# A change to a kernel

A Trainium2 kernel in raw Bass. Each change is traced through the code before it is run; then its result is given, and at the end why.

## The kernel

This version passes the check below. Parts that the changes do not touch are left out, as marked.

~~~python
import itertools
from collections import namedtuple
from contextlib import ExitStack
import numpy as np
import concourse.bass as bass
from concourse import mybir
ALU = mybir.AluOpType
ACT = mybir.ActivationFunctionType
F32 = mybir.dt.float32
I32 = mybir.dt.int32
BF16 = mybir.dt.bfloat16
AX = mybir.AxisListType.X
T = 4096
NB, S = 16, 256
TW = 512
NT = T // TW
C = 8
NC = S // C
# ... lines 19 to 37 left out
CONSTS = [
    ("ident", 128), ("one", 128), ("mean", 128), ("blk", 128), ("hid", 16),
# ... lines 40 to 54 left out
def constants():
    p = np.arange(128)
    c = {}
    c["ident"] = np.eye(128)
# ... lines 59 to 92 left out
MU, AD, SU, MX, MN = ALU.mult, ALU.add, ALU.subtract, ALU.max, ALU.min
# ... lines 94 to 97 left out
    def up(self):
        self.n += 1
        return self.n
class Signal:
    def __init__(self, sem, base):
        self.sem, self.base = sem, base
# ... lines 104 to 106 left out
def program(nc, xT, early, wts, bia, con, m1, m2, m3, outT):
    with ExitStack() as ctx:
# ... lines 109 to 128 left out
        BIG = [sb(f"big{i}", [128, T]) for i in range(4)] + [KE[:, 0, :], KE[:, 1, :]]
# ... lines 130 to 133 left out
        MW = sb("mw", [128, 8192])
# ... lines 135 to 137 left out
        PS = ctx.enter_context(nc.psum_tensor("ps", [128, 8, 512], F32))
# ... lines 139 to 147 left out
        def K(n, a=0, b=None):
            if n in EAT:
                return W(n, a, b)
            o, w = CAT[n]
            return CO[:, o + a:o + (w if b is None else b)]
# ... lines 153 to 161 left out
        def mm(e, out, lhsT, rhs, start=True, stop=True):
            return e.matmul(out, lhsT, rhs, start=start, stop=stop)
        def tr(e, out, a):
            n = a.shape[0]
            return e.transpose(out, a, K("ident")[0:n, 0:n])
# ... lines 167 to 171 left out
        def tt(e, out, a, b, op):
            return e.tensor_tensor(out, a, b, op)
        def ts(e, out, a, s1, s2, op0, op1=None, **kw):
            if op1 is None:
                return e.tensor_scalar(out, a, s1, None, op0)
            return e.tensor_scalar(out, a, s1, s2, op0, op1, **kw)
        def stt(e, out, a, s, b, op0, op1):
            return e.scalar_tensor_tensor(out=out, in0=a, scalar=s, in1=b, op0=op0, op1=op1)
        def ttr(e, out, a, b, acc):
            return e.tensor_tensor_reduce(out, a, b, 1.0, 0.0, MU, AD, acc)
        def red(e, out, a, op=AD):
            return e.tensor_reduce(out, a, AX, op)
        def cp(e, out, a):
            return e.tensor_copy(out, a)
        def sl(t):
            return slice(t * TW, (t + 1) * TW)
        def outer(a, n, b, m):
            return (a.rearrange("p (x y) -> p x y", y=1).broadcast_to((128, n, m)),
                    b.rearrange("p (x y) -> p x y", x=1).broadcast_to((128, n, m)))
# ... lines 191 to 198 left out
        dv, gv = sems("dve_step pool_step")
# ... lines 200 to 211 left out
        VT, X, XN, XR, KB, EK, Q, U8 = BIG
# ... lines 213 to 220 left out
        def ln_pe(e, q):
            for s in range(NT + 2):
# ... lines 223 to 226 left out
                if s > 1:
                    t = s - 2
                    e.wait_ge(ln_rcp, NT * (q.i - 1) + t + 1)
                    for j in range(4):
                        p = mm(e, PS[:, 2 + t % 2, 128 * j:128 * j + 128],
                               rst(t)[:, j:j + 1].broadcast_to((128, 128)), K("ident"))
# ... lines 233 to 257 left out
        def ln_dve(e, q):
            for s in range(NT + 2):
# ... lines 260 to 262 left out
                if 0 < s <= NT:
# ... lines 264 to 267 left out
                    e.reciprocal(rst(t), rst(t)).then_inc(ln_rcp, 1)
                if s > 1:
# ... lines 270 to 274 left out
                    else:
                        stt(e, q.dst[:, sl(t)], x[:, sl(t)], B(q.g), PS[:, 2 + t % 2, :], MU, MU).then_inc(ln_norm, 1)
# ... lines 277 to 280 left out
        def first_norm_pe(e):
            for s in range(NT + 2):
# ... lines 283 to 287 left out
                if s > 1:
# ... lines 289 to 292 left out
                    for j in range(4):
                        mm(e, PS[:, 4 + t % 2, 128 * j:128 * j + 128], rst2(t)[:, 4 + j:5 + j].broadcast_to((128, 128)), K("ident"))
                    for j in range(4):
                        p = mm(e, PS[:, 2 + t % 2, 128 * j:128 * j + 128], rst2(t)[:, j:j + 1].broadcast_to((128, 128)), K("ident"))
# ... lines 297 to 324 left out
        def first_norm_dve(e, dn):
            e.memset(eps11, 1e-11).then_inc(n0_eps, 1)
            for s in range(NT + 2):
# ... lines 328 to 330 left out
                if 0 < s <= NT:
                    t = s - 1
                    e.wait_ge(n0_sqrt, 2 * t + 2)
                    e.reciprocal(rst2(t), rst2(t)).then_inc(n0_rcp, 1)
                if s > 1:
                    t = s - 2
                    e.wait_ge(n0_bc, t + 1)
                    stt(e, BIG[3][:, sl(t)], BIG[2][:, sl(t)], B("nw"), PS[:, 4 + t % 2, :], MU, MU).then_inc(n0_xr, 1)
# ... lines 339 to 344 left out
        def quant_scale_dve(e, dn):
            e.wait_ge(tq_ps, 1)
            ts(e, qs[:, 2:4], PS[:, 6, 0:2], 1.0 / 65536, 1e-5, MU, AD).then_inc(dv, 1); e.wait_ge(dv, dn.up())
            e.reciprocal(qs[:, 4:6], qs[:, 2:4]).then_inc(dv, 1); e.wait_ge(dv, dn.up())
# ... lines 349 to 373 left out
        def ffn_dve(e, t0, x0, bias, dst, a, b=None, tiles=range(NT)):
            for t in tiles:
                e.wait_ge(ff_o, t0 + t + 1)
                stt(e, dst[:, sl(t)], PS[:, 4 + t % 2, :], bias, a[:, sl(t)], AD, AD).then_inc(ff_fin, 1)
# ... lines 378 to 396 left out
        def kqv_act(e):
            for t in range(NT):
# ... lines 399 to 403 left out
                act(e, VT[:, sl(t)], PS[:, 4 + t % 2, :], ACT.Copy).then_inc(kq_vc.sem, 1)
        def kqv_dve(e, dn):
# ... lines 406 to 408 left out
            for s in range(NT + 1):
# ... lines 410 to 418 left out
                if s > 0:
                    t = s - 1
                    e.wait_ge(*kq_kexp(t + 1))
                    stt(e, KB[:, sl(t)], PS[:, t % 2, :], 0.0, TMP[:, t % 2, :], MX, AD).then_inc(kq_kphi.sem, 1)
                    e.wait_ge(*kq_qexp(t + 1))
                    stt(e, Q[:, sl(t)], PS[:, 2 + t % 2, :], 0.0, TMP[:, 2 + t % 2, :], MX, AD).then_inc(kq_qphi.sem, 1)
                    e.wait_ge(*kq_kphi(t + 1))
                    tt(e, KB[:, sl(t)].rearrange("p (c n) -> p c n", c=4), KB[:, sl(t)].rearrange("p (c n) -> p c n", c=4),
                       K("par").rearrange("p (c n) -> p c n", c=1).broadcast_to((128, 4, 128)), MU).then_inc(kq_par.sem, 1)
# ... lines 428 to 439 left out
        NBt, FT = bt(256).rearrange("p (c s) -> p c s", s=8), bt(64).rearrange("p (c s) -> p c s", s=8)
        VS, EKS, KAP, CN = bt(NC), bt(NC), bt(NC), bt(NC)
        E2, REP = bt(128).rearrange("p (k c s) -> p k c s", k=2, s=8), bt(128).rearrange("p (k c s) -> p k c s", k=2, s=8)
        T8 = bt(64).rearrange("p (c s) -> p c s", s=8)
        TX = 82
        TAB = bt(NC * TX).rearrange("p (c x) -> p c x", x=TX)
        GRM = BIG[7][:, 0:384]
        Q5, T5, E5 = (BIG[7][:, 512 * k:512 * k + 512].rearrange("p (c t s) -> p c t s", t=8, s=8) for k in (1, 2, 3))
        one8_ = K("oneh")
        d_tab = nc.dram_tensor("d_tab", (NC, 128, TX), F32).ap()
# ... lines 450 to 454 left out
        def cv(buf, c):
            return buf[:, 128 * c:128 * c + 128]
        def chunk_pe(e, c):
            if c:
                e.wait_ge(*tb_mask(c))
            mm(e, PS[:, 5, 0:128], cv(KB, c), cv(EK, c))
            mm(e, PS[:, 5, 128:256], cv(EK, c), cv(EK, c))
            mm(e, PS[:, 5, 256:384], cv(VT, c), cv(VT, c)).then_inc(tb_gram.sem, 1)
            if c:
                e.wait_ge(*tb_tokc(3 * c))
            mm(e, PS[:, 6, 0:128], cv(XR, c), W("wv"))
            mm(e, PS[:, 6, 128:192], cv(EK, c), K("fold"))
            mm(e, PS[:, 6, 192:193], cv(KB, c), K("one")[:, 0:1]).then_inc(tb_tok.sem, 1)
# ... lines 468 to 477 left out
        def first_pe(e):
            for g in range(NC + 2):
                for c in chunks(g)[:1]:
                    chunk_pe(e, c)
                if g < NC:
# ... lines 483 to 500 left out
        def first_act(e):
            for g in range(NC):
# ... lines 503 to 509 left out
        def own(ap, n):
            return ap.rearrange("p (c s) -> p c s", s=1).broadcast_to((128, 8, n))
        def rows_of(ap):
            return (ap.rearrange("p c (t s) -> p c t s", s=1).broadcast_to((128, 8, 8, 8)),
                    ap.rearrange("p c (t s) -> p c t s", t=1).broadcast_to((128, 8, 8, 8)))
        ncrep, vrep = REP[:, 0], REP[:, 1]
        one_ = one8_.rearrange("p (c s) -> p c s", c=1).broadcast_to((128, 8, 8))
# ... lines 517 to 521 left out
        def sums_of_dve(e, dn, g):
# ... lines 523 to 529 left out
            tt(e, E5, one8_.rearrange("p (c t s) -> p c t s", c=1, s=1).broadcast_to((128, 8, 8, 8)), rows_of(gvv)[1], MU).then_inc(dv, 1)
            e.wait_ge(dv, dn.up())
            tt(e, Q5, *rows_of(gk), MU).then_inc(dv, 1); dn.up()
        def spread_dve(e, dn, g):
            c8 = slice(8 * g, 8 * g + 8)
            gk, gg, gvv = grams(g)
            nB = NBt[:, c8, :]
            e.wait_ge(*tb_rep(g + 1))
            cp(e, REP.rearrange("p k c s -> p (k c s)"), PS[:, 7, 0:128]).then_inc(tb_e5.sem, 1); e.wait_ge(*tb_e5(g + 1))
            tt(e, nB, ncrep, own(KAP[:, c8], 8), MU).then_inc(dv, 1); dn.up()
            tt(e, FT, gk, vrep, MU).then_inc(dv, 1); e.wait_ge(dv, dn.up())
            stt(e, FT, nB, 64.0, FT, MU, AD).then_inc(dv, 1); e.wait_ge(dv, dn.up())
            tt(e, T5, rows_of(FT)[0], rows_of(nB)[1], MU).then_inc(dv, 1); dn.up()
        def squares_dve(e, dn, g):
            nB = NBt[:, 8 * g:8 * g + 8, :]
# ... lines 545 to 552 left out
            cp(e, TAB[:, 8 * g:8 * g + 8, 0:78:11], Q5.rearrange("p c t s -> p c (t s)")[:, :, 0:64:9]).then_inc(dv, 1); dn.up()
        def rest_dve(e, dn, g):
            c8 = slice(8 * g, 8 * g + 8)
            gk, gg, gvv = grams(g)
            nB, tab, t80 = NBt[:, c8, :], TAB[:, c8, :], rows80(g)
# ... lines 558 to 567 left out
            red(e, tab[:, :, 81], T8).then_inc(dv, 1); e.wait_ge(dv, dn.up())
            tt(e, T8, gvv, one_, MU).then_inc(dv, 1); e.wait_ge(dv, dn.up())
            red(e, tab[:, :, 80], T8).then_inc(tb_tab.sem, 1); e.wait_ge(*tb_tab(g + 1))
        def gram_dve(e, dn, c):
            e.wait_ge(*tb_gram(c + 1))
            tt(e, GRM.rearrange("p (k b s) -> p k b s", k=3, b=NB), PS[:, 5, 0:384].rearrange("p (k b s) -> p k b s", k=3, b=NB),
               K("hid").rearrange("p (k b s) -> p k b s", k=1, s=1).broadcast_to((128, 3, NB, C)), MU).then_inc(tb_mask.sem, 1)
            e.wait_ge(*tb_mask(c + 1))
            red(e, G3[:, :, c, :], GRM.rearrange("p (k b s) -> p k s b", k=3, b=NB)).then_inc(dv, 1); e.wait_ge(dv, dn.up())
        def first_dve(e, dn):
            for g in range(NC + 2):
# ... lines 579 to 593 left out
        def fin0_dve(e, t):
            e.wait_ge(*f0_o(t + 1))
            stt(e, X[:, sl(t)], PS[:, 3 + t % 2, :], B("f2b"), X[:, sl(t)], AD, AD).then_inc(f0_fin.sem, 1)
            e.wait_ge(*f0_fin(t + 1))
            tt(e, X[:, sl(t)], X[:, sl(t)], BIG[2][:, sl(t)], AD).then_inc(f0_sum.sem, 1)
        def tables_sp(e):
            for g in range(4):
                e.wait_ge(*tb_tab(g + 1))
                e.dma_start(d_tab[8 * g:8 * g + 8].rearrange("c p x -> p c x"), TAB[:, 8 * g:8 * g + 8, :]).then_inc(s_tw, 16)
        U = BIG[7]
        Mst = U[:, 0:1024].rearrange("p (a d) -> p a d", a=8)
        XMK = [U[:, 1024 + 512 * i:1536 + 512 * i] for i in range(2)]
        BASE = U[:, 2048:2304]
        RTB = 3
        free = 2048 + NE
        RT = [MW[:, free + 656 * i:free + 656 * i + 656].rearrange("p (j x) -> p j x", x=TX) for i in range(RTB)]
        SC = MW[:, free + 656 * RTB:]
        pT0, pT1, sqp = SC[:, 0:128], SC[:, 128:256], SC[:, 256:384]
        ex, Dall = SC[:, 384:480], SC[:, 480:576]
        ex3, D = (ap.rearrange("p (j x) -> p j x", x=12) for ap in (ex, Dall))
        vw, vwr, mk, mk2 = (TMP[:, 8, 128 * i:128 * i + 128] for i in range(4))
        EK4 = [BIG[2 + c // 16][:, 256 * (c % 16):256 * (c % 16) + 256].rearrange("p (k n) -> p k n", k=2) for c in range(NC)]
        st = small(40)
        zv, Pv, rR, rr, wown, wc, wcr = (st[:, i:i + 1] for i in range(1, 8))
        xyc = small(13)
        X2, YE, CE = xyc[:, 0:4], xyc[:, 4:9], xyc[:, 9:13]
        qv = CE[:, 2:3]
        x10, pv = st[:, 14:24], st[:, 24:32]
        C2 = small(16).rearrange("p (t x) -> p t x", x=2)
        one8r = small(8)
        rp8, Rc, Wst, tmp8 = small(8), small(8), small(8), small(8)
        heat_w, heat_x = K("colr", 0, 64).bitcast(BF16), K("colr", 0, 192).bitcast(BF16)
        corr = PS[:, 4, 0:256].rearrange("p (k n) -> p k n", k=2)
        ORDER = (0, 2, 4, 6, 1, 3, 5, 7)
        s_rt = [sem(f"d_rt{i}") for i in range(RTB)]
        s_ek = sem("d_ek")
        retire()
        sc_cross, sc_next, sc_p0, sc_p0e, sc_p1, sc_p2, sc_p3, sc_exp, sc_rc, sc_up, sc_sum = signals(
            "tensor", 31, 30, 31, 31, 31, 31, 31, 31, 32, 256, 124)
        sc_base, sc_sq, sc_w, sc_r, sc_rcc, sc_scl, sc_new = signals(
            "scalar", 30, 31, 256, 256, 31, 248, 124)
        sc_zero, = signals("gpsimd", 2)
        sc_vw, sc_wc, sc_xm, sc_ex, sc_rp, sc_vwr, sc_x, sc_z, sc_pT, sc_m, sc_last = signals(
            "vector", 32, 32, 31, 31, 32, 32, 256, 256, 62, 8, 32)
        def tok(c, a=0, b=128):
            return KE[:, :, 128 * c + a:128 * c + b]
        def cross_pe(e, c):
            if c > 1:
                e.wait_ge(*sc_xm(c - 1))
            mm(e, PS[:, 0, 0:256], cv(EK, c - 1), tok(c))
            mm(e, PS[:, 0, 256:512], K("one"), tok(c)).then_inc(sc_cross.sem, 1)
        def moved(a):
            return PS[:, (2, 3, 5, 6)[a // 2], 128 * (a % 2):128 * (a % 2) + 128]
        def rescale_pe(e, c):
            e.wait_ge(*sc_rp(c))
            mm(e, PS[:, 4, 256:264], K("rselA"), rp8).then_inc(sc_rc.sem, 1)
        def update_pe(e, c):
            if c > 1:
                e.wait_ge(*sc_new(4 * (c - 1)))
            e.wait_ge(*sc_vwr(c))
            if c == 1:
                e.wait_ge(s_ek, 16 * 32)
            for mean in range(2):
                for a in ORDER:
                    r32 = slice(32 * (a // 2), 32 * (a // 2) + 32)
                    if mean:
                        mm(e, moved(a), K("hm", 128 * (a % 2), 128 * (a % 2) + 128)[r32, :], wcr[r32, :].broadcast_to((32, 128)),
                           start=False, stop=(c == NC and a % 2 == 1)).then_inc(sc_up.sem, 1)
                    else:
                        mm(e, moved(a), EK4[c - 1][r32, a % 2, :], vwr[r32, :], start=(a % 2 == 0), stop=False)
        def sums_pe(e, c):
            for k in range(4):
                e.wait_ge(*sc_scl(8 * (c - 1) + 2 * k + 2))
                mm(e, PS[:, (2, 3, 5, 6)[k], 0:256], K("ident"), U[:, 256 * k:256 * k + 256], start=False, stop=True).then_inc(sc_sum.sem, 1)
        def heat_pe(e, n):
            for _ in range(n):
                mm(e, PS[:, 1, 128:512], heat_w, heat_x)
        def scan_pe(e):
            cross_pe(e, 1)
            for c in range(NC):
                if c:
                    e.wait_ge(*sc_vw(c))
                    e.wait_ge(*sc_xm(c))
                    mm(e, PS[:, 1, 0:128], vw, XMK[c % 2][:, 0:128], start=True, stop=False)
# ... lines 678 to 692 stand in the diff
                    update_pe(e, c)
                    sums_pe(e, c)
                if c + 2 < NC:
                    cross_pe(e, c + 2)
                if c and c + 1 < NC:
                    for a in range(8):
                        if a % 2 == 0:
                            e.wait_ge(*sc_new(4 * (c - 1) + a // 2 + 1))
                        p = mm(e, corr[:, :, 16 * a:16 * a + 16], Mst[:, a, :], tok(c + 1, 16 * a, 16 * a + 16), start=(a == 0), stop=(a == 7))
                        if a == 7:
                            p.then_inc(sc_next.sem, 1)
                        if a % 2:
                            heat_pe(e, 1 if a == 7 else 3)
            rescale_pe(e, NC)
            update_pe(e, NC)
        def scan_act(e):
            for c in range(NC):
                if c:
                    if c > 1:
                        e.wait_ge(*sc_next(c - 1))
                        act(e, BASE, PS[:, 4, 0:256], ACT.Copy).then_inc(sc_base.sem, 1)
                    e.wait_ge(*sc_pT(2 * c - 1))
                    act(e, sqp, pT0, ACT.Square).then_inc(sc_sq.sem, 1)
                    e.wait_ge(*sc_rc(c))
                    act(e, Rc, PS[:, 4, 256:264], ACT.Copy).then_inc(sc_rcc.sem, 1)
                    e.wait_ge(*sc_rcc(c))
                    for a in range(5):
                        scaled_act(e, a)
                for t in range(C):
                    e.wait_ge(*sc_z(8 * c + t + 1))
                    act(e, Wst[:, t:t + 1], zv, ACT.Sqrt, scale=-1.0, bias=YE[:, 1:2]).then_inc(sc_w.sem, 1)
                    e.wait_ge(*sc_x(8 * c + t + 1))
                    act(e, Pv, X2[:, 0:1], ACT.Sqrt, scale=Wst[:, t:t + 1], bias=CE[:, 0:1]).then_inc(sc_r.sem, 1)
                    if c and t < 3:
                        scaled_act(e, 5 + t)
                    elif c and t < 7:
                        k = t - 3
                        e.wait_ge(*sc_sum(4 * (c - 1) + k + 1))
                        act(e, U[:, 256 * k:256 * k + 256], PS[:, (2, 3, 5, 6)[k], 0:256], ACT.Copy).then_inc(sc_new.sem, 1)
        def scaled_act(e, a):
            act(e, Mst[:, a, :], Mst[:, a, :], ACT.Identity, scale=Rc[:, a:a + 1]).then_inc(sc_scl.sem, 1)
        def scan_pool(e):
            e.memset(BIG[2][:, :], 0.0).then_inc(sc_zero.sem, 1)
            e.memset(BIG[3][:, :], 0.0).then_inc(sc_zero.sem, 1)
        def scan_sp(e):
            e.wait_ge(s_tw, 64)
            e.wait_ge(stage_end, 3 * 3)
            for c in range(RTB):
                table_sp(e, c)
            for hh in range(2):
                e.wait_ge(*sc_zero(hh + 1))
                for b in range(NB):
                    q = slice(8 * b, 8 * b + 8)
                    e.dma_start(BIG[2 + hh][q, :].rearrange("p (c x) -> p c x", x=256)[:, :, 64 * (b % 4):64 * (b % 4) + 64],
                                EKT[q, 16 * hh:16 * hh + 16, :]).then_inc(s_ek, 16)
            for c in range(RTB, NC):
                e.wait_ge(*sc_last(c - RTB + 1))
                table_sp(e, c)
        def table_sp(e, c):
            e.dma_start(RT[c % RTB].rearrange("p j x -> p (j x)"),
                        d_tab[c].rearrange("(b s) x -> b (s x)", s=8).rearrange("b (o n) -> b o n", o=1).broadcast_to((NB, 8, 8 * TX))
                        ).then_inc(s_rt[c % RTB], 16)
        def state_dve(e, dn):
            e.memset(Mst, 0.0).then_inc(dv, 1); e.wait_ge(dv, dn.up())
            e.memset(SC[:, 384:576], 0.0).then_inc(dv, 1); e.wait_ge(dv, dn.up())
            e.memset(xyc, 0.0).then_inc(dv, 1); e.wait_ge(dv, dn.up())
            e.memset(CE[:, 0:1], 1e-5).then_inc(dv, 1); e.wait_ge(dv, dn.up())
        def moved_dve(e, c, a):
# ... lines 761 to 768 stand in the diff
            if c > 1:
                e.wait_ge(*sc_up(8 * (c - 1)))
# ... lines 771 to 828 stand in the diff
            stt(e, D[:, t, 10:11], D[:, t, 9:10], T_[:, t + 1, 80:81], D[:, t + 1, t:t + 1], MU, AD).then_inc(dv, 1)
            return dn.up()
        def start_dve(e, dn, T_, t):
# ... lines 832 to 838 stand in the diff
                    head_dve(e, dn, c)
                D0 = PS[:, 7, 0:96].rearrange("p (j x) -> p j x", x=12) if c else D
                tt(e, YE[:, 1:2], T_[:, 0, 80:81], D0[:, 0, 11:12], AD).then_inc(dv, 1); e.wait_ge(dv, dn.up())
                tt(e, zv, D0[:, 0, 8:9], YE[:, 1:2], MN).then_inc(sc_z.sem, 1)
                if c:
                    cp(e, Dall, PS[:, 7, 0:96]).then_inc(dv, 1); e.wait_ge(dv, dn.up())
                n_A = ahead_dve(e, dn, T_, 0)
                n_E = start_dve(e, dn, T_, 0)
                if c == 0:
# ... lines 848 to 861 stand in the diff
                    e.wait_ge(dv, n_E)
                    stt(e, YE[:, 0:4], X2, w_, CE, MU, AD).then_inc(dv, 1); n_Y = dn.up()
                    e.wait_ge(dv, n_D)
                    stt(e, D[:, t + 1:8, 11], D[:, t + 1:8, t], w_, D[:, t + 1:8, 11], MU, AD).then_inc(dv, 1); n_F = dn.up()
                    e.wait_ge(*sc_r(8 * c + t + 1))
                    e.wait_ge(dv, n_Y)
                    stt(e, zv, D[:, t + 1, 8:9], Pv, YE[:, 1:2], MU, MN).then_inc(sc_z.sem, 1)
                    if t + 2 < C:
                        n_A = ahead_dve(e, dn, T_, t + 1)
                    stt(e, CE[:, 0:3:2], YE[:, 0:5:4], 1e-5, YE[:, 2:3].broadcast_to((128, 2)), MU, AD).then_inc(dv, 1); n_E = dn.up()
# ... lines 872 to 878 stand in the diff
            for a in range(8):
                moved_dve(e, NC, a)
        retire()
        mo_turn, mo_fold, mo_out = signals("tensor", 8, 8, 16)
        mo_tcp, mo_fcp = signals("scalar", 8, 8)
        mo_add, = signals("vector", 16)
        X0, X1_ = BIG[1], BIG[0]
        NA = NB // 2
        def mo_pe(e):
            for s in range(NA + 2):
                if s < NA:
                    if s > 1:
                        e.wait_ge(*mo_tcp(s - 1))
                    tr(e, PS[:, s % 2, 0:128], Mst[:, s, :]).then_inc(mo_turn.sem, 1)
                if s > 1:
                    a = s - 2
                    e.wait_ge(*mo_fcp(a + 1))
                    if a > 1:
                        e.wait_ge(*mo_add(2 * (a - 1)))
                    for r in range(2):
                        h = slice(64 * r, 64 * r + 64)
                        mm(e, PS[:, 4 + 2 * (a % 2) + r, 0:256], TMP[h, 2 + a % 2, 0:128],
                           Q[h, :].rearrange("p (c b j) -> p b c j", b=NB, c=NC)[:, 2 * a + r]).then_inc(mo_out.sem, 1)
                if 0 < s <= NA:
                    a = s - 1
                    e.wait_ge(*mo_tcp(a + 1))
                    if a > 1:
                        e.wait_ge(*mo_fcp(a - 1))
                    mm(e, PS[:, 2 + a % 2, 0:128], TMP[:, a % 2, 0:128], W("wout")).then_inc(mo_fold.sem, 1)
        def mo_act(e):
            for s in range(NA + 1):
                if s < NA:
                    if s > 1:
                        e.wait_ge(*mo_fold(s - 1))
                    e.wait_ge(*mo_turn(s + 1))
                    act(e, TMP[:, s % 2, 0:128], PS[:, s % 2, 0:128], ACT.Copy).then_inc(mo_tcp.sem, 1)
                if s > 0:
                    a = s - 1
                    if a > 1:
                        e.wait_ge(*mo_out(2 * (a - 1)))
                    e.wait_ge(*mo_fold(a + 1))
                    act(e, TMP[:, 2 + a % 2, 0:128], PS[:, 2 + a % 2, 0:128], ACT.Copy).then_inc(mo_fcp.sem, 1)
        def mo_dve(e):
            for n in range(NB):
                e.wait_ge(*mo_out(n + 1))
                tt(e, X1_[:, n * S:(n + 1) * S].rearrange("p (c j) -> p c j", c=NC),
                   X0[:, :].rearrange("p (c b j) -> p b c j", b=NB, c=NC)[:, n],
                   PS[:, 4 + n % 4, 0:256].rearrange("p (c j) -> p c j", c=NC), AD).then_inc(mo_add.sem, 1)
        XG, XA, QF, KF = BIG[2], BIG[3], BIG[4], BIG[5]
        XN1 = BIG[1]
        gn_st, gn_ps, gn_var, gn_sd, gn_ab = sems("gn_stats gn_groups gn_var gn_dev gn_affine")
        gs, gs2, gsc = small(32), small(32), small(32)
        bst = TMP[:, 8, 0:96].rearrange("p (n x) -> p n x", x=6)
        agg = TMP[:, 8, 96:128].rearrange("p (n x) -> p n x", x=2)
        def gnorm_pe(e, i):
            e.wait_ge(gn_st, i + 1)
            mm(e, PS[:, 0, 0:32], K("g8"), gs).then_inc(gn_ps, 1)
        def gnorm_dev_act(e, i):
            e.wait_ge(gn_var, i + 1)
            act(e, gsc[:, 0:16], gsc[:, 0:16], ACT.Sqrt, bias=K("eps5")).then_inc(gn_sd, 1)
        def gnorm_rows_act(e, i, src, dst, rows):
            e.wait_ge(gn_ab, i + 1)
            for n in rows:
                act(e, dst[:, n * S:(n + 1) * S], src[:, n * S:(n + 1) * S], ACT.Identity,
                    scale=gsc[:, n:n + 1], bias=gsc[:, 16 + n:17 + n])
        def gnorm_rows_dve(e, dn, src, rows):
            for n in rows:
                e.bn_stats(bst[:, n, :], src[:, n * S:(n + 1) * S]).then_inc(dv, 1); k = dn.up()
                if n > rows[0]:
                    e.wait_ge(dv, k - 1 if n == rows[0] + 1 else k - 2)
                    e.bn_aggr(agg[:, n - 1, :], bst[:, n - 1, :]).then_inc(dv, 1); dn.up()
            e.wait_ge(dv, dn.n)
            e.bn_aggr(agg[:, rows[-1], :], bst[:, rows[-1], :]).then_inc(dv, 1); e.wait_ge(dv, dn.up())
        def gnorm_means_dve(e, dn, i):
            tt(e, gs[:, 16:32], agg[:, :, 0], agg[:, :, 0], MU).then_inc(dv, 1); e.wait_ge(dv, dn.up())
            tt(e, gs[:, 16:32], gs[:, 16:32], agg[:, :, 1], AD).then_inc(dv, 1); dn.up()
            cp(e, gs[:, 0:16], agg[:, :, 0]).then_inc(dv, 1); e.wait_ge(dv, dn.up())
            e.drain().then_inc(gn_st, 1)
        def gnorm_var_dve(e, dn, i):
            e.wait_ge(gn_ps, i + 1)
            cp(e, gs2, PS[:, 0, 0:32]).then_inc(dv, 1); e.wait_ge(dv, dn.up())
# ... lines 960 to 962 left out
        def gnorm_apply_dve(e, dn, i, src, dst, g_, b_):
            e.wait_ge(gn_sd, i + 1)
            e.reciprocal(gsc[:, 0:16], gsc[:, 0:16]).then_inc(dv, 1); e.wait_ge(dv, dn.up())
# ... lines 966 to 976 left out
        def qk_pe(e):
            for s in range(NU + 2):
# ... lines 979 to 983 left out
                if s > 1:
                    u = s - 2
                    e.wait_ge(*qk_rcp(u + 1))
                    for j in range(4):
                        p = mm(e, PS[:, 3 + u % 2, 128 * j:128 * j + 128], rst(u)[:, j:j + 1].broadcast_to((128, 128)), K("ident"))
# ... lines 989 to 1008 left out
        def qk_dve(e):
            for s in range(NU + 2):
                if s < NU:
                    e.wait_ge(*qk_sq(s + 1))
                    tt(e, (KF if s % 2 else QF)[:, sl(s // 2)].rearrange("p (a n) -> p a n", a=2),
                       PS[:, s % 3, :].rearrange("p (a n) -> p a n", a=2),
                       K("dk" if s % 2 else "dq").rearrange("p (a n) -> p a n", a=1).broadcast_to((128, 2, 256)),
                       MU).then_inc(qk_dec.sem, 1)
                if 0 < s <= NU:
# ... lines 1018 to 1021 left out
                    e.reciprocal(rst(u), rst(u)).then_inc(qk_rcp.sem, 1)
# ... lines 1023 to 1131 left out
        def ret_pool(e):
            for n in range(NB):
                i = n % 2
                for h in range(2):
# ... lines 1136 to 1138 left out
                    tt(e, VM[i][:, h], VTK[i][:, h, :].rearrange("p (r n) -> p r n", r=1).broadcast_to((128, 4, 128)),
# ... lines 1140 to 1145 left out
        def ret_add_dve(e, n):
            c0 = n * S
            e.wait_ge(*re_o(n + 1))
            stt(e, XA[:, c0:c0 + S], PS[:, 7, 0:256], B("ob1"), XN1[:, c0:c0 + S], AD, AD).then_inc(re_xa.sem, 1)
        def ret_dve(e):
            ret_sbd_dve(e, 0)
            for s in range(4 * NB):
                n, k, hh = s // 4, s % 4, s // 2
                for g in (2 * (s % 2), 2 * (s % 2) + 1):
# ... lines 1155 to 1157 left out
                    tt(e, S1[hh % 3][:, g, :].rearrange("p (r n) -> p r n", r=4), PS[:, g, :].rearrange("p (r n) -> p r n", r=4),
                       K("tri").rearrange("p (r n) -> p r n", r=1).broadcast_to((128, 4, 128)), MU).then_inc(re_sm.sem, 1)
# ... lines 1160 to 1167 left out
        def bc(ap, n):
            return ap.rearrange("p (b e) -> p b e", e=1).broadcast_to((128, 32, n))
        def b32(ap):
            return ap.rearrange("p (b e) -> p b e", b=1).broadcast_to((128, 32, 8))
# ... lines 1172 to 1176 left out
        def logits_dve(e, dn, i, n, bias, dst, bank=0):
            e.wait_ge(lg_ps, i)
            if bias is None:
                cp(e, dst[:, 0:32 * n], PS[:, bank, 0:32 * n]).then_inc(dv, 1); e.wait_ge(dv, dn.up())
            else:
                tt(e, r3(dst, n), r3(PS[:, bank, :], n),
                   bias.rearrange("p (b e) -> p b e", b=1).broadcast_to((128, 32, n)), AD).then_inc(dv, 1)
# ... lines 1184 to 1188 left out
        def softmax_dve(e, dn, i, n):
            lg, m, z = R[0], sm_m, sm_z
            red(e, m, r3(lg, n), MX).then_inc(dv, 1); e.wait_ge(dv, dn.up())
            tt(e, r3(lg, n), r3(lg, n), bc(m, n), SU).then_inc(sm_arg, 1)
            e.wait_ge(sm_exp, i)
            red(e, z, r3(lg, n)).then_inc(dv, 1); e.wait_ge(dv, dn.up())
            e.reciprocal(z, z).then_inc(dv, 1); e.wait_ge(dv, dn.up())
# ... lines 1196 to 1272 left out
        def count1_dve(e, dn):
# ... lines 1274 to 1293 left out
            red(e, ab, l3, MX).then_inc(dv, 1); e.wait_ge(dv, dn.up())
# ... lines 1295 to 1298 left out
        def weights1_dve(e, dn):
# ... lines 1300 to 1302 left out
            red(e, ab, l3).then_inc(dv, 1); e.wait_ge(dv, dn.up())
            e.reciprocal(ab, ab).then_inc(dv, 1); e.wait_ge(dv, dn.up())
# ... lines 1305 to 1310 left out
        def de_pe(e):
            wtok = r3(LG, 4)
            e.wait_ge(s_m1, 16)
            for g in range(2 * DU + 2):
                if g < 2 * DU:
                    u, j = g // 2, g % 2
                    x, t = u // NT, u % NT
                    if j == 0:
                        if u > 1:
                            e.wait_ge(*de_gcp(u - 1))
                        for k in range(4):
                            p = mm(e, PS[:, 6 + u % 2, 128 * k:128 * k + 128],
                                   wtok[:, 4 * t + k, x:x + 1].broadcast_to((128, 128)), K("ident"))
# ... lines 1324 to 1348 left out
        def de_dve(e):
            for u in range(DU):
# ... lines 1351 to 1354 left out
                stt(e, g_, PS[:, 4 + u % 2, :], B("eb2", x, x + 1), g_, AD, MU).then_inc(de_mul.sem, 1)
# ... lines 1356 to 1405 left out
        def prefix_dve(e, dn, i, out, tmp):
            e.wait_ge(tk_pre, i)
            cp(e, tmp, PS[:, 0, 256:512]).then_inc(dv, 1); e.wait_ge(dv, dn.up())
            x, y = tmp, out
            for sh in (1, 2, 4, 8, 16):
                cp(e, y[:, 0:8 * sh], x[:, 0:8 * sh]).then_inc(dv, 1); e.wait_ge(dv, dn.up())
# ... lines 1412 to 1431 left out
        def topk_dve(e, dn):
            cp(e, EYE8.rearrange("p (b e) -> p b e", e=8),
               K("ident")[0:8, 0:8].rearrange("p (b e) -> p b e", b=1).broadcast_to((8, 16, 8))).then_inc(tk_prob.sem, 1)
# ... lines 1435 to 1450 left out
        def spread_thr_pe(e):
            e.wait_ge(*tk_thr(59))
            mm(e, PS[:, 7, 0:8], thr[0:8, :].broadcast_to((8, 128)), K("ident")[0:8, 0:8]).then_inc(tk_rep.sem, 1)
        def chosen_dve(e, dn):
            e.wait_ge(*tk_rep(1))
            cp(e, thr8, PS[:, 7, 0:8]).then_inc(dv, 1); e.wait_ge(dv, dn.up())
# ... lines 1457 to 1466 left out
        def places_pool(e, gn):
# ... lines 1468 to 1471 left out
            for sh in (1, 2, 4, 8, 16):
                cp(e, k3(y)[:, :, 0:8 * sh], k3(x)[:, :, 0:8 * sh]).then_inc(gv, 1); gn.up()
# ... lines 1474 to 1482 left out
        def digits_dve(e, dn):
            e.wait_ge(*tk_pl(1))
            pi = HIT.bitcast(I32)
            cp(e, pi, PLC).then_inc(dv, 1); e.wait_ge(dv, dn.up())
            ts(e, PLC.bitcast(I32), pi, 4, None, ALU.arith_shift_right).then_inc(dv, 1); e.wait_ge(dv, dn.up())
            cp(e, PHI, PLC.bitcast(I32)).then_inc(dv, 1); e.wait_ge(dv, dn.up())
            ts(e, PLC.bitcast(I32), pi, 15, None, ALU.bitwise_and).then_inc(dv, 1); e.wait_ge(dv, dn.up())
            cp(e, PLO, PLC.bitcast(I32)).then_inc(dv, 1); e.wait_ge(dv, dn.up())
# ... lines 1491 to 1509 left out
        def list_dve(e):
            e.wait_ge(*tk_cp(2))
            for hh in range(2):
                for e4 in range(4):
                    q = slice(32 * e4, 32 * e4 + 32)
                    c = 32 * (4 * hh + e4)
                    stt(e, IDX[q, hh, :], LST[hh][q, c + 16:c + 32], 128.0, LST[hh][q, c:c + 16], MU, AD).then_inc(tk_ix.sem, 1)
# ... lines 1517 to 1583 left out
        def win_dve(e, dn):
            e.wait_ge(*tk_tc(1))
            e.wait_ge(*tk_bc(1))
            for s in range(32 + 3):
# ... lines 1588 to 1591 left out
                if s < 32:
# ... lines 1593 to 1596 left out
                    stt(e, sc_, PS[:, s % 3, 0:wk(s)], SCL, K("band") if s % 2 else K("band0"), MU, AD).then_inc(wn_arg.sem, 1)
                    e.wait_ge(*wn_arg(s + 1))
                    red(e, wm[:, s:s + 1], sc_, MX).then_inc(wn_sub.sem, 1)
                    e.wait_ge(*wn_sub(s + 1))
                    ts(e, wm[:, s:s + 1], wm[:, s:s + 1], -1.0, None, MU).then_inc(wn_neg.sem, 1)
                if 0 < s <= 32:
# ... lines 1603 to 1605 left out
                    e.reciprocal(wz[:, k:k + 1], wz[:, k:k + 1]).then_inc(wn_rz.sem, 1)
# ... lines 1607 to 1622 left out
        def kn_pe(e):
            for s in range(NT + 2):
                if s > 0:
# ... lines 1626 to 1629 left out
                    for j in range(nb):
                        p = mm(e, PS[:, u % 3, 128 * j:128 * j + m], rst(u)[0:m, j:j + 1].broadcast_to((m, 128)), K("ident")[0:m, 0:m])
# ... lines 1632 to 1657 left out
        def kn_dve(e, dn):
            for s in range(NT + 2):
                if s <= NT:
# ... lines 1661 to 1666 left out
                    e.reciprocal(r, r).then_inc(kn_rcp.sem, 1)
# ... lines 1668 to 1730 left out
        def mem_dve(e):
            for u in range(NT + 1):
                kn_, h2, df, n = mun(u)
                e.wait_ge(*me_pr(u + 1))
                stt(e, df, PS[:, 6 + u % 2, 0:n], B("memb"), TMP[:, u % 6, 0:n], AD, SU).then_inc(me_df.sem, 1)
# ... lines 1736 to 1768 left out
        def grad_dve(e, dn):
# ... lines 1770 to 1773 left out
            stt(e, wnew, W("memT"), gsx[:, 1:2], wnew, MU, AD).then_inc(gr_new.sem, 1)
# ... lines 1775 to 1834 left out
        def blank(r):
            return zeros.rearrange("p (r n) -> p r n", r=1).broadcast_to((128, r, 256))
# ... lines 1837 to 1955 left out
        def top1_dve(e, dn):
# ... lines 1957 to 1959 left out
            red(e, m, p3, MX).then_inc(dv, 1); e.wait_ge(dv, dn.up())
            tt(e, p3, p3, bc(m, 8), ALU.is_equal).then_inc(dv, 1); e.wait_ge(dv, dn.up())
            tt(e, p3, p3, K("desc").rearrange("p (b e) -> p b e", b=1).broadcast_to((128, 32, 8)), MU).then_inc(dv, 1)
            e.wait_ge(dv, dn.up())
            red(e, m, p3, MX).then_inc(dv, 1); e.wait_ge(dv, dn.up())
            tt(e, p3, p3, bc(m, 8), ALU.is_equal).then_inc(tk_in, 1); e.wait_ge(tk_in, 1)
            red(e, cnt8, R[0].rearrange("p (b e) -> p e b", e=8)).then_inc(t1_cnt.sem, 1)
            e.wait_ge(*t1_tot(1))
            ts(e, e1, PS[:, 1, 0:8], 127.0, None, AD).then_inc(dv, 1); e.wait_ge(dv, dn.up())
            cp(e, nt.bitcast(I32), e1).then_inc(dv, 1); e.wait_ge(dv, dn.up())
            ts(e, e1.bitcast(I32), nt.bitcast(I32), 7, None, ALU.arith_shift_right).then_inc(dv, 1); e.wait_ge(dv, dn.up())
            cp(e, nt, e1.bitcast(I32)).then_inc(dv, 1); e.wait_ge(dv, dn.up())
            cp(e, e1, nt).then_inc(dv, 1); e.wait_ge(dv, dn.up())
            x, y = e1, e2
            for sh in (1, 2, 4):
                cp(e, y[:, 0:sh], x[:, 0:sh]).then_inc(dv, 1); e.wait_ge(dv, dn.up())
# ... lines 1976 to 1983 left out
            red(e, m, r3(pre, 8)).then_inc(dv, 1); e.wait_ge(dv, dn.up())
            cp(e, IXP, m).then_inc(t1_ix.sem, 1)
            tt(e, oh, *outer(K("i40"), 40, x, 8), ALU.is_ge).then_inc(dv, 1); e.wait_ge(dv, dn.up())
            red(e, expf, oh).then_inc(dv, 1); e.wait_ge(dv, dn.up())
            ts(e, expf, expf, 7.0, None, MN).then_inc(dv, 1); e.wait_ge(dv, dn.up())
            cp(e, EXI, expf).then_inc(dv, 1); e.wait_ge(dv, dn.up())
# ... lines 1990 to 1992 left out
            tt(e, pr4, oh.rearrange("p i (j e) -> p i j e", j=1).broadcast_to((128, 40, 4, 8)),
               B("m3b1").rearrange("p (i e j) -> p i j e", i=1, e=8).broadcast_to((128, 40, 4, 8)), MU).then_inc(dv, 1)
            e.wait_ge(dv, dn.up())
            red(e, b1t, pr4).then_inc(dv, 1); e.wait_ge(dv, dn.up())
# ... lines 1997 to 2026 left out
        def qkv_dve(e):
            for t in range(NT):
                e.wait_ge(*l3_v(t + 1))
                tt(e, VF3[:, 4 * t:4 * t + 4, :], PS[:, 4 + t % 2, :].rearrange("p (b d) -> p b d", b=4),
                   B("bv3").rearrange("p (b d) -> p b d", b=1).broadcast_to((128, 4, 128)), AD).then_inc(l3_vc.sem, 1)
# ... lines 2032 to 2055 left out
        def energy_dve(e):
            e.wait_ge(*en_rt(NT))
            red(e, et[:, 0:1], esum).then_inc(en_sum.sem, 1)
# ... lines 2059 to 2061 left out
            stt(e, KF3[:, :], EN[:, :], et[:, 1:2], KF3[:, :], ALU.is_gt, MU)
# ... lines 2063 to 2109 left out
        def e3_pe(e):
            e.wait_ge(s_m3, 16)
            for s in range(NI + 2):
# ... lines 2113 to 2127 left out
                if s > 1:
# ... lines 2129 to 2133 left out
                    e.matmul(o, ohT[:, i:i + 1].broadcast_to((128, 128)), W("b2r"), start=True, stop=False)
# ... lines 2135 to 2155 left out
        def e3_dve(e):
            e.memset(BIG[1][:, 2048:4096], ONES).then_inc(e3_one.sem, 1)
            cp(e, IDB, K("ident"))
# ... lines 2159 to 2166 left out
            for s in range(NI + 2):
# ... lines 2168 to 2176 left out
                if s > 1:
                    i = s - 2
                    e.wait_ge(*e3_y(i + 1))
                    cp(e, tile(i), PS[:, 4 + i % 2, 0:128]).then_inc(e3_o.sem, 1)
# ... lines 2181 to 2190 left out
        def build_pool(e, gn, n):
            i = n % 2
            for j, src in ((0, QF3), (1, KF3)):
# ... lines 2194 to 2197 left out
                cp(e, pq[:, 0, :], x_).then_inc(gv, 1); e.wait_ge(gv, gn.up())
                tt(e, RES, x_, pq[:, 0, :], SU).then_inc(gv, 1); e.wait_ge(gv, gn.up())
                cp(e, pq[:, 1, :], RES).then_inc(gv, 1); e.wait_ge(gv, gn.up())
                tt(e, RES, RES, pq[:, 1, :], SU).then_inc(gv, 1); e.wait_ge(gv, gn.up())
                cp(e, pq[:, 2, :], RES).then_inc(at_parts.sem, 1); e.wait_ge(*at_parts(2 * n + j + 1))
# ... lines 2203 to 2238 left out
        def maxparts_pool(e, gn, n):
# ... lines 2240 to 2244 left out
            cp(e, MXB[i][:, :, 0, :], MX_[i]).then_inc(gv, 1); e.wait_ge(gv, gn.up())
            tt(e, MXR, MX_[i], MXB[i][:, :, 0, :], SU).then_inc(gv, 1); e.wait_ge(gv, gn.up())
            cp(e, MXB[i][:, :, 1, :], MXR).then_inc(gv, 1); e.wait_ge(gv, gn.up())
            tt(e, MXR, MXR, MXB[i][:, :, 1, :], SU).then_inc(gv, 1); e.wait_ge(gv, gn.up())
            cp(e, MXB[i][:, :, 2, :], MXR).then_inc(at_m3.sem, 1)
        def attend_pool(e, gn):
# ... lines 2251 to 2255 left out
            for n in range(NB):
# ... lines 2257 to 2261 left out
                cp(e, V32[i][:, :, :, 0:8], VF3[:, 2 * n:2 * n + 2, :].rearrange("p a (h d) -> p a h d", d=8)).then_inc(at_v.sem, 1)
# ... lines 2263 to 2310 left out
        def out_pe(e, n):
# ... lines 2312 to 2318 left out
            for a_ in range(2):
                p = mm(e, PS[:, 5, 128 * a_:128 * a_ + 128], YG[:, 2 * n + a_, :], K("ident"), start=False, stop=(a_ == 1))
# ... lines 2321 to 2360 left out
        def maxima_dve(e, n, h):
            i, m = n % 2, 16 * n + h
            e.wait_ge(*at_ms(m + 1))
            red(e, MX_[i][:, :, head(h)], PS[:, mbank(m), :].rearrange("p (h n) -> p h n", h=2), MX).then_inc(at_mx.sem, 1)
# ... lines 2365 to 2367 left out
        def sums_dve(e, n, hf):
            e.wait_ge(*at_t(2 * n + hf + 1))
            e.reciprocal(ZR[:, 16 * hf:16 * hf + 16].rearrange("p (x b) -> p x b", x=2),
                         TMP[:, hf, :].rearrange("p (x b d) -> p x b d", x=2, d=32)[:, :, :, 8]).then_inc(at_rz.sem, 1)
        def normed_dve(e, n, hf):
            e.wait_ge(*at_rz(3 * n + hf + 1))
            p = tt(e, CX.rearrange("p (b x d) -> p x b d", x=4, d=8)[:, 2 * hf:2 * hf + 2],
                   TMP[:, hf, :].rearrange("p (x b d) -> p x b d", x=2, d=32)[:, :, :, 0:8],
                   ZR[:, 16 * hf:16 * hf + 16].rearrange("p (x b d) -> p x b d", x=2, d=1).broadcast_to((128, 2, 8, 8)), MU)
# ... lines 2377 to 2383 left out
        def added_out_dve(e, n):
            c0 = n * S
            e.wait_ge(*at_o(n + 1))
            stt(e, X1_[:, c0:c0 + S], PS[:, 5, 0:256], B("bo3"), X1_[:, c0:c0 + S], AD, AD).then_inc(at_x.sem, 1)
# ... lines 2388 to 2685 left out
def kernel(**inp):
# ... lines 2687 to 2698 left out
    def row(a):
        return np.broadcast_to(a.reshape(1, -1), (128, a.size))
# ... lines 2701 to 2731 left out
    arrays = {
        "xT": f["L0_attn_x"].reshape(NB, NC, C, 128).transpose(3, 1, 0, 2).reshape(128, T),
# ... lines 2734 to 2748 left out
~~~

## The check

Each version is built for the chip and then run in the instruction-level simulator with its race detector on. The run must end, and the outputs must be finite and agree with the reference within bounds. A version can fail by a data race, a semaphore race, a deadlock, NaN or inf, wrong values, a read of memory that it has not written, or a refusal by the build. The simulator fills memory that was never written with NaN and refuses most reads of bytes that still belong to an earlier tile. The race detector takes semaphore waits and drains, with what follows from them, as order. Queue order serves between TensorE's matmuls and transposes, except in the row-tile case below; on another engine it does not order a compute instruction's write after an earlier compute instruction's read, whatever the distance. It also counts as data races, when nothing orders them, two engines on one PSUM bank and 32-partition quadrant, reads included; two matmuls from different row tiles of one tiling mode into one bank and quadrant; and two Pool instructions in which different Q7 cores both read or both write the same 16 partitions, the cores being counted from each operand's start partition. A wait on an engine's compute instruction covers its earlier compute instructions. Most reads of SBUF or PSUM bytes last written under another tensor's name are refused, padding included.

## Change 1, to the kernel above

~~~diff
--- before.py
+++ after.py
@@ -678,15 +678,17 @@
                     e.wait_ge(*sc_wc(c))
                     mm(e, PS[:, 1, 0:128], wc.broadcast_to((128, 128)), XMK[c % 2][:, 256:384], start=False, stop=True).then_inc(sc_p0.sem, 1)
                     mm(e, PS[:, 2, 256:384], vw, XMK[c % 2][:, 128:256], start=True, stop=False)
+                    mm(e, PS[:, 2, 256:384], wc.broadcast_to((128, 128)), XMK[c % 2][:, 384:512], start=False, stop=True).then_inc(sc_p0e.sem, 1)
+                    if c > 1:
+                        e.wait_ge(*sc_base(c - 1))
+                    rescale_pe(e, c)
                     e.wait_ge(*sc_pT(2 * c - 1))
                     mm(e, PS[:, 5, 0:128], pT0, cv(VT, c)).then_inc(sc_p1.sem, 1)
-                    mm(e, PS[:, 2, 256:384], wc.broadcast_to((128, 128)), XMK[c % 2][:, 384:512], start=False, stop=True).then_inc(sc_p0e.sem, 1)
+                    e.wait_ge(*sc_pT(2 * c))
+                    mm(e, PS[:, 6, 0:128], pT1, cv(VT, c)).then_inc(sc_p3.sem, 1)
                     mm(e, PS[:, 3, 257:258], pT0, K("one")[:, 0:1])
                     e.wait_ge(*sc_sq(c))
                     mm(e, PS[:, 3, 256:257], sqp, K("one")[:, 0:1]).then_inc(sc_p2.sem, 1)
-                    e.wait_ge(*sc_pT(2 * c))
-                    mm(e, PS[:, 6, 0:128], pT1, cv(VT, c)).then_inc(sc_p3.sem, 1)
-                    rescale_pe(e, c)
                     heat_pe(e, 2)
                     e.wait_ge(*sc_ex(c))
                     mm(e, PS[:, 7, 0:96], K("blk"), ex).then_inc(sc_exp.sem, 1)
@@ -761,8 +763,8 @@
             e.wait_ge(*sc_up(8 * (c - 1) + 4 + a // 2 + 1))
             e.wait_ge(*sc_new(4 * (c - 1)))
             stt(e, Mst[:, a, :], Mst[:, a, :], Rc[:, a:a + 1], moved(a), MU, AD).then_inc(sc_m.sem, 1)
-        def weights_dve(e, dn, c):
-            ttr(e, tmp8, Wst, one8_, wown).then_inc(dv, 1); e.wait_ge(dv, dn.up())
+        def weights_dve(e, dn, c, n_w):
+            e.wait_ge(dv, n_w)
             ts(e, vw, VTOK[:, c - 1, :], wown, None, MU).then_inc(sc_vw.sem, 1)
             tt(e, wc, wown, CN[:, c - 1:c], MU).then_inc(sc_wc.sem, 1)
         def scaled_dve(e, dn, c):
@@ -771,58 +773,73 @@
             ts(e, wcr, wc, rR, None, MU).then_inc(dv, 1); dn.up()
             e.wait_ge(*sc_vw(c))
             ts(e, vwr, vw, rR, None, MU).then_inc(sc_vwr.sem, 1)
-        def tail_dve(e, dn, c):
+        def root_dve(e, dn, c):
             e.wait_ge(*sc_r(8 * c))
-            e.reciprocal(rR, Pv).then_inc(dv, 1); e.wait_ge(dv, dn.up())
+            e.reciprocal(rR, Pv).then_inc(dv, 1)
+            return dn.up()
+        def spans_dve(e, c, n_r):
+            e.wait_ge(dv, n_r)
             if c > 1:
                 e.wait_ge(*sc_rc(c - 1))
             ts(e, rp8, K("pairm"), rR, None, MU).then_inc(sc_rp.sem, 1)
-            tt(e, rr, rR, rR, MU).then_inc(dv, 1); dn.up()
         def added_dve(e, c, k, dst, src, done):
             e.wait_ge(*done(c))
             if c == 1:
                 cp(e, dst, src).then_inc(sc_pT.sem, 1)
             else:
-                e.wait_ge(*sc_base(c - 1))
+                if k == 0:
+                    e.wait_ge(*sc_base(c - 1))
                 tt(e, dst, BASE[:, 128 * k:128 * k + 128], src, AD).then_inc(sc_pT.sem, 1)
         def head_dve(e, dn, c):
-            tail_dve(e, dn, c)
-            ts(e, one8r, one8_, rR, 2.0, MU, MU).then_inc(dv, 1); e.wait_ge(dv, dn.up())
-            tt(e, qv, qv, rr, MU).then_inc(dv, 1); e.wait_ge(dv, dn.up())
-            ts(e, CE[:, 0:1], qv, 1e-5, None, AD).then_inc(dv, 1); dn.up()
+            T_ = RT[c % RTB]
+            e.wait_ge(s_rt[c % RTB], 16 * (c // RTB) + 16)
+            cp(e, C2[:, :, 0], T_[:, :, 81]).then_inc(dv, 1); dn.up()
+            n_r = root_dve(e, dn, c)
+            n_C = pairs_dve(e, dn, T_)
+            spans_dve(e, c, n_r)
             added_dve(e, c, 0, pT0, PS[:, 1, 0:128], sc_p0)
+            owns_dve(e, dn, T_, n_C)
+            added_dve(e, c, 1, pT1, PS[:, 2, 256:384], sc_p0e)
+            tt(e, rr, rR, rR, MU).then_inc(dv, 1); n_rr = dn.up()
+            ts(e, one8r, one8_, rR, 2.0, MU, MU).then_inc(dv, 1); dn.up()
             scaled_dve(e, dn, c)
-            pairs_dve(e, dn, c)
             e.wait_ge(*sc_p1(c))
             tt(e, mk.rearrange("p (b s) -> p b s", b=NB), PS[:, 5, 0:128].rearrange("p (b s) -> p b s", b=NB),
                K("hid").rearrange("p (b s) -> p b s", s=1).broadcast_to((128, NB, C)), MU).then_inc(dv, 1); n_m = dn.up()
-            added_dve(e, c, 1, pT1, PS[:, 2, 256:384], sc_p0e)
+            e.wait_ge(*sc_p3(c))
+            e.tensor_tensor_reduce(mk2, PS[:, 6, 0:128], K("ident"), 1.0 / 8192, 0.0, MU, AD, x10[:, 9:10]).then_inc(dv, 1); dn.up()
             e.wait_ge(dv, n_m)
-            red(e, pv, mk.rearrange("p (b s) -> p s b", b=NB)).then_inc(dv, 1); e.wait_ge(dv, dn.up())
+            red(e, pv, mk.rearrange("p (b s) -> p s b", b=NB)).then_inc(dv, 1); n_p = dn.up()
+            e.wait_ge(dv, n_rr)
+            tt(e, qv, qv, rr, MU).then_inc(dv, 1); n_q = dn.up()
+            e.wait_ge(*sc_p2(c))
+            tt(e, rr, rr, PS[:, 3, 256:257], MU).then_inc(dv, 1); n_s = dn.up()
+            e.wait_ge(dv, n_p)
             tt(e, x10[:, 0:8], G3[:, 0, c, :], pv, MU).then_inc(dv, 1); n_L = dn.up()
             ttr(e, tmp8, pv, one8_, x10[:, 8:9]).then_inc(dv, 1); dn.up()
             e.wait_ge(dv, n_L)
-            e.wait_ge(*sc_p2(c))
-            stt(e, x10[:, 0:8], NBt[:, c, :], PS[:, 3, 257:258], x10[:, 0:8], MU, AD).then_inc(dv, 1); dn.up()
-            e.wait_ge(*sc_p3(c))
-            e.tensor_tensor_reduce(mk2, PS[:, 6, 0:128], K("ident"), 1.0 / 8192, 0.0, MU, AD, x10[:, 9:10]).then_inc(dv, 1); dn.up()
-            tt(e, rr, rr, PS[:, 3, 256:257], MU).then_inc(dv, 1); e.wait_ge(dv, dn.up())
-            ts(e, ex3[:, :, 11], one8_, rr, None, MU).then_inc(dv, 1); e.wait_ge(dv, dn.up())
+            stt(e, x10[:, 0:8], NBt[:, c, :], PS[:, 3, 257:258], x10[:, 0:8], MU, AD).then_inc(dv, 1); n_x = dn.up()
+            e.wait_ge(dv, n_s)
+            ts(e, ex3[:, :, 11], one8_, rr, None, MU).then_inc(dv, 1); n_f = dn.up()
+            e.wait_ge(dv, n_f)
             tt(e, ex3[:, :, 0:10], *outer(one8r, 8, x10, 10), MU).then_inc(sc_ex.sem, 1)
+            e.wait_ge(dv, n_q)
+            ts(e, CE[:, 0:1], qv, 1e-5, None, AD).then_inc(dv, 1); n_c = dn.up()
             if c + 1 < NC:
                 cross_dve(e, c + 1)
+            e.wait_ge(dv, n_c)
             e.wait_ge(*sc_exp(c))
         def cross_dve(e, c):
             e.wait_ge(*sc_cross(c))
             tt(e, XMK[c % 2].rearrange("p (k n) -> p k n", k=4), PS[:, 0, :].rearrange("p (k n) -> p k n", k=4),
                K("blk").rearrange("p (k n) -> p k n", k=1).broadcast_to((128, 4, 128)), MU).then_inc(sc_xm.sem, 1)
-        def pairs_dve(e, dn, c):
-            T_ = RT[c % RTB]
-            e.wait_ge(s_rt[c % RTB], 16 * (c // RTB) + 16)
-            cp(e, C2[:, :, 0], T_[:, :, 81]).then_inc(dv, 1); dn.up()
-            tt(e, C2[:, 0:7, 1], T_[:, 1:8, 80], T_[:, 0:7, 81], MU).then_inc(dv, 1); e.wait_ge(dv, dn.up())
+        def pairs_dve(e, dn, T_):
+            tt(e, C2[:, 0:7, 1], T_[:, 1:8, 80], T_[:, 0:7, 81], MU).then_inc(dv, 1)
+            return dn.up()
+        def owns_dve(e, dn, T_, n_C):
+            e.wait_ge(dv, n_C)
             tt(e, C2[:, 0:7, 1], C2[:, 0:7, 1], T_[:, 1:8, :].rearrange("p j x -> p (j x)")[:, 0:6 * (TX + 11) + 1:TX + 11], AD).then_inc(dv, 1)
-            e.wait_ge(dv, dn.up())
+            dn.up()
         def twice(ap):
             return ap.rearrange("p (r x) -> p r x", x=2) if ap.shape[1] == 4 else ap.rearrange("p (r x) -> p r x", r=1).broadcast_to((128, 2, 2))
         def ahead_dve(e, dn, T_, t):
@@ -832,7 +849,11 @@
             stt(e, CE[:, 1:2], CE[:, 0:1], T_[:, t + 1, 80:81], D[:, t + 1, 11:12], MU, AD).then_inc(dv, 1)
             return dn.up()
         def scan_dve(e, dn):
-            pairs_dve(e, dn, 0)
+            e.wait_ge(s_rt[0], 16)
+            cp(e, C2[:, :, 0], RT[0][:, :, 81]).then_inc(dv, 1); dn.up()
+            n_C = pairs_dve(e, dn, RT[0])
+            owns_dve(e, dn, RT[0], n_C)
+            e.wait_ge(dv, dn.n)
             for c in range(NC):
                 T_ = RT[c % RTB]
                 if c:
@@ -848,14 +869,17 @@
                     cross_dve(e, 1)
                 for t in range(C):
                     w_ = Wst[:, t:t + 1]
-                    e.wait_ge(*sc_w(8 * c + t + 1))
-                    e.wait_ge(dv, n_A)
                     if t == C - 1:
+                        e.wait_ge(*sc_w(8 * c + t + 1))
+                        ttr(e, tmp8, Wst, one8_, wown).then_inc(dv, 1); n_w = dn.up()
+                        e.wait_ge(dv, n_A)
                         stt(e, X2[:, 0:1], C2[:, t, 0:1], w_, D[:, t, 9:10], MU, AD).then_inc(sc_x.sem, 1)
-                        weights_dve(e, dn, c + 1)
+                        weights_dve(e, dn, c + 1, n_w)
                         e.wait_ge(*sc_x(8 * c + t + 1))
                         stt(e, qv, X2[:, 0:1], w_, qv, MU, AD).then_inc(sc_last.sem, 1)
                         break
+                    e.wait_ge(*sc_w(8 * c + t + 1))
+                    e.wait_ge(dv, n_A)
                     stt(e, twice(X2), twice(C2[:, t, 0:2]), w_, twice(D[:, t, 9:11]), MU, AD).then_inc(sc_x.sem, 1)
                     stt(e, D[:, t + 1:8, t:10], T_[:, t + 1:8, 11 * t:10 * t + 10], w_, D[:, t + 1:8, t:10], MU, AD).then_inc(dv, 1); n_D = dn.up()
                     e.wait_ge(*sc_x(8 * c + t + 1))
@@ -872,7 +896,8 @@
                     if t + 2 < C:
                         e.wait_ge(dv, n_E)
                         n_E = start_dve(e, dn, T_, t + 1)
-            tail_dve(e, dn, NC)
+            n_r = root_dve(e, dn, NC)
+            spans_dve(e, NC, n_r)
             scaled_dve(e, dn, NC)
             e.wait_ge(*sc_rc(NC))
             cp(e, Rc, PS[:, 4, 256:264]).then_inc(dv, 1); e.wait_ge(dv, dn.up())
~~~

### Trace

1. Hunks in order.
   - scan_pe: the second p0e matmul (bank 2) moves up, a wait on `sc_base(c - 1)` is added and `rescale_pe` (bank 4) moves ahead of the pT waits, and p3 (bank 6) moves ahead of p2 (bank 3).
   - weights_dve: the `ttr` into `wown` is replaced by a wait on `n_w`.
   - tail_dve is split into root_dve (`rR`) and spans_dve (`rp8`), and `rr` moves into head_dve.
   - added_dve: the base wait is kept for k == 0 only.
   - head_dve is reordered, with named ticks n_r, n_C, n_rr, n_m, n_p, n_q, n_s, n_x, n_f, n_c. It touches `C2`, `rr`, `qv`, `CE`, `x10`, `pv`, `mk`, `mk2` and `ex3`.
   - pairs_dve is split into pairs_dve and owns_dve.
   - scan_dve: new start code, `ttr` into `wown` at t = 7, and root_dve plus spans_dve at the end.

2. Can the new PE order deadlock? At c = 1, PE issues p0 and p0e, then waits in `rescale_pe` on `sc_rp(1)`. DVE gives that in spans_dve, after `sc_r(8)` and n_r, before any wait on a PE result of this chunk. DVE's k = 0 add needs p0 and its k = 1 add needs p0e, both issued already. PE then gets `sc_pT(1)` and `sc_pT(2)`. ACT gives `sc_sq` after `sc_pT(2*c - 1)`. DVE's waits on p1, p3 and p2 follow PE's new order. For c = 2 the base wait needs `sc_next(1)`, issued by PE at the end of trip 1. At c = 31 the count is `sc_base(30)`, the last of 30. No cycle appears.

3. Does the earlier rescale collide in bank 4? It writes `PS[:, 4, 256:264]` while ACT reads `PS[:, 4, 0:256]` into BASE. `e.wait_ge(*sc_base(c - 1))` stands before it, and ACT's earlier `Rc` copy of trip c-1 lies before that instruction. The start flag clears the bank's has_written bits but not its data, as the Trainium skill's PSUM page says. The corr group starts again with `start=(a == 0)`, after `sc_new(4 * (c - 1) + 1)`, which follows ACT's `Rc` copy. Bank 4 is in order.

4. Do the other banks overlap with readers? DVE reads bank 1 for pT0, while `heat_pe(e, 2)` writes bank 1 only after `sc_pT(2*c)`. Bank 2 is next written in `update_pe`, after `sc_ex(c)`, which comes after both adds. Banks 5, 6 and 3 are next written there too; DVE's read of `PS[:, 3, 256:257]` and of `PS[:, 3, 257:258]` both precede `sc_ex`. ACT's copies out of banks 2, 3, 5 and 6 in trip c-1 precede `sc_w(8*(c-1)+8)`, which DVE waits on before `vw`. These are ordered.

5. BASE and pT: the k = 1 add drops its base wait, but the k = 0 call stands earlier on the same queue and holds it. ACT's next BASE write needs `sc_next(c)`, which PE issues after waiting on `sc_pT(2*c)`. pT1's old reader is p3 of trip c-1, which DVE waited on. That holds for pT0 through p2 as well.

6. C2 and `rR`: the copy into `C2[:, :, 0]` overwrites what t = 7 read in `stt(e, X2[:, 0:1], C2[:, t, 0:1], ...)`; DVE waits `sc_x(8*c + t + 1)` afterwards, so that read has finished. owns_dve waits n_C before its in-place add. `rR` is read by spans_dve after n_r. `wc` in scaled_dve was written before the reciprocal, so the n_r wait covers it.

7. Now `rr`, a single column `st[:, 4]` since `rr` is the fourth name of range(1, 8). Its accesses in head_dve at c = 1 run:
   - `tt(e, rr, rR, rR, MU)` gives n_rr.
   - `e.wait_ge(dv, n_rr)`, then `tt(e, qv, qv, rr, MU)` reads `rr` and gives n_q.
   - `e.wait_ge(*sc_p2(c))`, then `tt(e, rr, rr, PS[:, 3, 256:257], MU)` writes `rr` and gives n_s.
   
   Is the qv read finished before that write? The only wait between them is on sc_p2, a PE tick.

8. What does `sc_p2(1)` imply? PE raises it after `sc_sq(1)`, `sc_pT(2)`, p1 and p3. The latest DVE instruction reached through that chain is the pT1 add, which stands before even the `rr` square. The qv multiply is issued much later, after `sc_p1`, `sc_p3`, n_m and the `pv` reduction. So sc_p2 can be met with the qv multiply still in flight. n_q itself is waited on only before `ts(e, CE[:, 0:1], qv, ...)`, and n_p is waited on after the `rr` write, besides being older than n_q.

9. Does Vector queue order rescue it? The check states that on an engine other than TensorE queue order does not order a write after an earlier read, at any distance. The removed line was `tt(e, qv, qv, rr, MU).then_inc(dv, 1); e.wait_ge(dv, dn.up())`, which gave this order before. Its wait went with the reordering. The pair is therefore unordered in every trip c = 1 to 31: a write-after-read race on `rr`. The order in silicon probably keeps the value, as qv reads one element per partition first, so the values would stay right.

10. Remaining places. `ex3[:, :, 11]` reads `rr` after n_s. The outer product reads `one8r`, `x10[:, 0:10]` and is held by n_f, which follows n_x, n_s and the reductions. `CE[:, 0:1]` reads qv after n_q. `pv` is rewritten only next trip, behind many waits. `wown` is read after n_w, and `ttr` into `tmp8` at t = 7 follows waits that cover the earlier `tmp8` write. The final root_dve and spans_dve keep the n_r wait and `sc_rc(31)`. No second fault is found here.

11. Weighing: no deadlock, bank conflict or wrong value was found. The one fault is the unguarded overwrite of `rr` by the product with `PS[:, 3, 256:257]` right after the qv multiply reads it. It rests on no particular schedule, since nothing at all orders the pair. The race detector is expected to report it at the first chunk, c = 1.

Verdict before the run: it fails with a data race (chance of passing: 4 in 100).

### Result

The version passed the check. It also gave the right result on a Trainium2 chip.

## Why change 1 passed

A near version failed with a data race:

~~~text
PsumBankConflict: PSUM bank conflict (core 0): PE WRITE(ps) and the earlier Activation READ(ps) both use PSUM bank 4, partitions 0-31, and nothing orders them: the earlier instruction is Activation instruction #225 and engine PE is only synchronized with Activation instructions through #224.
Prior Instruction I-12774 : ACT Activation wait:S[tensor_1]>=9 out=[dt.float32@big7_set+2048:[[4096, 128], [1, 256]]] in=[dt.float32@ps_set+2048:[[4096, 128], [1, 256]], 0, 1, 0] func=ActivationFunctionType.Copy  update:S[scalar_8]++1
[cut]
~~~

From that version to this one:

~~~diff
--- before.py
+++ after.py
@@ -680,4 +680,6 @@
                     mm(e, PS[:, 2, 256:384], vw, XMK[c % 2][:, 128:256], start=True, stop=False)
                     mm(e, PS[:, 2, 256:384], wc.broadcast_to((128, 128)), XMK[c % 2][:, 384:512], start=False, stop=True).then_inc(sc_p0e.sem, 1)
+                    if c > 1:
+                        e.wait_ge(*sc_base(c - 1))
                     rescale_pe(e, c)
                     e.wait_ge(*sc_pT(2 * c - 1))
~~~

The riskiest move is `rescale_pe` ahead of the pT waits. Its matmul writes `PS[:, 4, 256:264]`, in the bank from which ACT copies `PS[:, 4, 0:256]` into `BASE`.

In the old order PE first waited on `sc_pT(2 * c)`. DVE gave that only after `sc_base(c - 1)`, so the copy was covered. Moved up, `rescale_pe` itself waits only on `sc_rp(c)`. That reaches back through `rR` to `sc_r(8 * c)`, ACT's last square root of the previous trip, and the `BASE` copy is ACT's next instruction. This fits the message: PE is synchronized through #224, and #225 is the copy reading `ps_set+2048` (bank 4) into `big7_set+2048`. The PE instruction is not named, but the printed code leaves only the `rescale_pe` matmul: it is the first PE write to bank 4 after `sc_next(c - 1)`, and the later `corr` writes stand behind the `sc_pT` waits, which cover the copy.

The added `e.wait_ge(*sc_base(c - 1))` under `if c > 1:` closes it; at c = 1 no `BASE` copy exists. The deciding rule comes from the check and the message: two engines on one bank and quadrant must be ordered, disjoint columns or not. The PSUM page of the Trainium skill says such overlap raises an error on trn2. The near version was not run on a chip here.

The trace in hindsight. Steps 9 and 11 went wrong in their verdict; steps 7 and 8 only list the accesses and waits, and do so correctly. The trace took `tt(e, qv, qv, rr, MU)` followed by `tt(e, rr, rr, PS[:, 3, 256:257], MU)` as an almost certain report, at 4 chances in 100 of passing. Its reading of the waits is right: `sc_p2` does not cover the multiply, and n_q is waited on only later. The stated check rule would make this a race, yet the run reported none, and nothing printed explains the silence. The writer also reads `rr` in place; a detector keeping only the latest read per engine would miss the pair, but that is a guess, not run.

For the chip, the VectorE page of the Trainium skill says that the next op does not start until the pipe empties, but also that an op that is not held starts earlier, so the page alone does not settle this pair. The right result on the chip agrees with step 9's "probably keeps the value", though its reason was thin.

Step 3 reached the real danger and its closing line correctly, but step 11 gave it no weight.

To carry over. When a matmul moves ahead of waits on another engine, list every access to its PSUM bank that those waits covered indirectly, and check that another wait, direct or through other engines, still covers them, even for disjoint columns.
